# A change to a kernel

A Trainium2 kernel in raw Bass. Each change is traced through the code before it is run; then its result is given, and at the end why.

## The inputs

The reference program's inputs, by name, type and shape:

~~~text
L0_attn_x: float32 [4, 1024, 128]
L0_attn_w_qkv: float32 [128, 16, 192]
L0_attn_w_out: float32 [16, 64, 128]
L0_ffn_attention_mask: float32 [4, 1, 512, 512]
L0_ffn_position_ids: int32 [4, 512]
L0_ffn_router_w: float32 [128, 1]
L0_ffn_router_b: float32 [1]
L0_ffn_wq: float32 [128, 128]
L0_ffn_wk: float32 [128, 128]
L0_ffn_wv: float32 [128, 128]
L0_ffn_wo: float32 [128, 128]
L0_ffn_w1: float32 [128, 512]
L0_ffn_w2: float32 [512, 128]
L0_ffn_ln1: float32 [128]
L0_ffn_ln2: float32 [128]
L0_c: float32 [4, 128]
L0_wmod: float32 [128, 768]
L1_attn_Wq: float32 [128, 128]
L1_attn_bq: float32 [128]
L1_attn_Wk: float32 [128, 128]
L1_attn_bk: float32 [128]
L1_attn_Wv: float32 [128, 128]
L1_attn_bv: float32 [128]
L1_attn_Wo: float32 [128, 128]
L1_attn_bo: float32 [128]
L1_ffn_router_w: float32 [8, 128]
L1_ffn_expert_weights: float32 [8, 128, 128]
L1_c: float32 [4, 128]
L1_wmod: float32 [128, 768]
~~~

## The kernel

This version passes the check below. Parts that the changes do not touch are left out, as marked.

~~~python
from contextlib import ExitStack
import numpy as np
import concourse.bass as bass
from concourse import mybir
from concourse.alu_op_type import AluOpType as ALU
ACT = mybir.ActivationFunctionType
AX = mybir.AxisListType.X
F32 = mybir.dt.float32
BF16 = mybir.dt.bfloat16
I32 = mybir.dt.int32
P = 128
D = 128
B = 4
S = 1024
T = S // P
HALF = S // 2
# ... lines 17 to 26 left out
E = 8
# ... lines 28 to 38 left out
NP = H // 2
# ... lines 40 to 65 left out
UNITS = NG * C
UI = 32
NI1 = UNITS * UI
US = UI // 2
STEPS1 = UNITS * US
LEAD = 24
# ... lines 72 to 90 left out
def uses_of_pairs1(b):
    order = []
    for k in range(-LEAD, STEPS1):
        if k + LEAD < STEPS1:
            order.append(("max", k + LEAD))
        if k + LEAD in ROWS_AT:
            order.append(("row", ROWS_AT[k + LEAD]))
        if k in CTX_AT:
            order.append(("ctx", CTX_AT[k]))
        if k in OUT_AT and b + 1 < B:
            order.append(("out", OUT_AT[k]))
        for step in LATE_STEPS[b].get(k, ()) if b in LATE_STEPS else ():
            if step[0][0] != "~":
# ... lines 104 to 110 stand in the diff
            "o_s", "o_sT", "wo0", "~h2", "hn2", "w1f", "w2f", "sct0", "sct1"]
PREP = ["~lnc_a", "~lnc_b", "lnc0", "lnc1", "pj0", "pj1", "rt0", "rt1", "pj2", "pj3", "rt2", "rt3", "v1_0", "v1_1", "~split"]
VALUES1 = ["v1_0", "v1_1"]
LNA = ["~lna_a", "~lna_b", "lna0", "lna1"]
NSLOT = NP * NI
def prep_of(b):
    return PREP if b < B - 1 else ["~" + s if s in VALUES1 else s for s in PREP]
# ... lines 118 to 135 stand in the diff
    first, last = (12, 82) if a == 1 else (1, 82)
    for n, step in enumerate(steps):
        slots[first + n * (last - first) // len(steps)].append(step)
# ... lines 139 to 144 left out
    if a >= 2:
        slots[0].insert(0, ("ctx7", a - 2))
    for c in range(C):
# ... lines 148 to 155 stand in the diff
        if step[0][0] != "~":
            k = first + n * (last - first) // banked
            n += 1
            at.setdefault(k, []).append(step)
# ... lines 160 to 166 stand in the diff
def side_order():
    order = chain_of(-1)
    for a in range(B):
        for steps in SLOT_STEPS[a]:
# ... lines 171 to 177 stand in the diff
def shape_constants():
# ... lines 179 to 219 left out
def adaln_kernel(nc, i, out):
# ... lines 221 to 224 left out
    with ExitStack() as ctx:
# ... lines 226 to 237 left out
        ones_bf = sb("ones_bf", [P, P], BF16)
# ... lines 239 to 261 left out
        experts = stage[:, S:2 * S].rearrange("p (e d) -> p e d", e=E)
        xs3 = [sb(f"x_b{n}", [P, T, D]) for n in range(3)]
        h_room = sb("h", [P, T, D + 2])
        h, extra = h_room[:, :, 0:D], h_room[:, :, D:D + 2]
        hTs = [sb(f"hT{n}", [P, S]) for n in range(2)]
        mod0 = [sb(f"mod0{n}", [P, 4, D]) for n in range(2)]
        mod1 = sb("mod1", [P, 2, D])
# ... lines 269 to 279 left out
        q_bf = sb("q_bf", [P, S], BF16)
# ... lines 281 to 360 left out
        lg = sb("lg", [P, T, E])
# ... lines 362 to 367 left out
        coef = sb("coef", [P, T, E])
# ... lines 369 to 371 left out
        banks = [ctx.enter_context(nc.psum_tensor(f"banks{n}", [P, 2, HALF], F32)) for n in range(4)]
        bank = [banks[n // 2][:, n % 2, :] for n in range(8)]
# ... lines 374 to 396 left out
        def sem(name):
            return sems[name]
        def filled(eng, step):
            side.of(step)
            eng.wait_ge(sem("side_mm"), SIDE[step] + 1)
        def read_out(eng, step):
            eng.wait_ge(sem("side_out"), SIDE[step] + 1)
        def stacks_loaded(eng, count):
            for g in range(NG):
                eng.wait_ge(sem(f"stacks{g}"), 16 * LOADS1 * count)
# ... lines 407 to 413 left out
        def _(sp):
# ... lines 415 to 417 left out
            def load_x(b):
                sp.dma_start(xs3[b % 3][:, :, :], i["L0_attn_x"][b, :, :].rearrange("(t p) d -> p t d", p=P)).then_inc(sem(f"x_in{b % 3}"), 16)
            w_pairs = i["L0_attn_w_qkv"].rearrange("e (p h) n -> p e h n", h=2)
            def load_weights(n):
                if n:
                    sp.wait_ge(sem("qk_proj"), 4 * n)
                    sp.wait_ge(sem("v_proj"), 2 * n)
                for k in range(2):
                    sp.dma_start(w_qk[k][:, :].rearrange("e (h d) -> e h d", h=2), w_pairs[n % NP, :, :, k * HD0:(k + 1) * HD0]).then_inc(sem("w_pair"), 16)
                sp.dma_start(w_v[:, :].rearrange("e (h d) -> e h d", h=2), w_pairs[n % NP, :, :, 2 * HD0:]).then_inc(sem("w_pair"), 16)
# ... lines 428 to 465 left out
            def inverses_load(n):
# ... lines 467 to 469 left out
                if n >= 2 * NP and n % NP == 0:
                    filled(sp, ("ctx7", n // NP - 2))
                rows = inv_dram[n].rearrange("(s c) m -> s (c m)", c=C)
                for s in range(2):
                    sp.dma_start(inv_bc[s * HD0:(s + 1) * HD0, :], rows[s:s + 1, :].broadcast_to([HD0, S])).then_inc(sem("inv_loaded"), 16)
            def tables_free(b):
# ... lines 476 to 484 stand in the diff
                    sp.wait_ge(sem("x_final"), T // 2 * m + r + 1)
                    sp.dma_start(out[m, 2 * r * P:2 * (r + 1) * P, :].rearrange("(k p) d -> p k d", p=P), xs3[m % 3][:, 2 * r:2 * r + 2, :]).then_inc(sem("stored"), 16)
                yield MOE[-1]
            def mod_side(b):
                tables_free(b)
                if b:
                    for part in "ml":
                        sp.wait_ge(sem("scratch_k" + part), 16 * b)
                sp.dma_start(mask_in, i["L0_ffn_attention_mask"][b, 0, :, :].rearrange("(c p) n -> p c n", p=P)).then_inc(sem("mask_in"), 16)
                sp.dma_start(w1, i["L0_ffn_w1"]).then_inc(sem("w_ffn"), 16)
                sp.dma_start(w2, i["L0_ffn_w2"].rearrange("(c p) n -> p c n", p=P)).then_inc(sem("w_ffn"), 16)
# ... lines 496 to 503 stand in the diff
                n = "qk".index(a)
                sp.wait_ge(sem("split_" + part), 4 * b + 2 * n + 2)
                if b:
                    stacks_loaded(sp, b)
                sp.dma_start(scratch[a][part], split[a][part]).then_inc(sem(f"scratch_{a}{part}"), 16)
            def prep_side(b):
                for s in prep_of(b):
                    if s[-4:] == "v1_0":
                        split_out(b, "q", "h")
                    if s == "~split":
                        for a, part in ("qm", "ql", "kh", "km", "kl"):
                            split_out(b, a, part)
                    yield s
            def stack_group(b, g):
# ... lines 518 to 530 left out
                for a, dst in (("k", ks[g]), ("q", qs[g])):
                    for part in "hml":
                        sp.wait_ge(sem(f"scratch_{a}{part}"), 16 * (b + 1))
                        for row, *parts in TERMS:
                            if parts["qk".index(a)] == part:
                                src = scratch[a][part].rearrange("(g a d) t -> a d g t", a=2, d=HD)
# ... lines 537 to 544 left out
            def lna_side(b):
                if b >= 3:
                    sp.wait_ge(sem("stored"), 64 * (b - 2))
                    load_x(b)
                for s in LNA:
# ... lines 550 to 568 stand in the diff
                    n = NP * a + p
                    for k in range(NI):
# ... lines 571 to 580 left out
                        if k == 6 and n + 2 < PAIRS and (p + 1 < NP or a == 0):
                            load_weights(n + 2)
                        if a and p == NP - 1 and k == 1:
                            stack_group(a - 1, 0)
                        for s, of in SLOT_STEPS[a][p * NI + k]:
                            if s not in ("den", "ctx7") and s[:2] != "op":
                                assert next(steps) == s
                assert next(steps, None) is None
# ... lines 589 to 594 stand in the diff
                    inverses_store(last)
# ... lines 596 to 605 stand in the diff
                sp.dma_start(ones_bf_dram[:, g, :], k_bf[0:2, :]).then_inc(sem("setup_ones"), 16)
# ... lines 607 to 622 stand in the diff
        def _(pool):
# ... lines 624 to 630 left out
            pool.memset(q_bf[0:K_ALL - K_ST, :], 0.0).then_inc(sem("setup_ones"), 1)
            for count, (ap, value) in enumerate(fills):
                set_once(count, ap, value)
            def cast_queries(n):
# ... lines 635 to 637 left out
                for c in range(C):
                    cols = slice(c * HALF, (c + 1) * HALF)
# ... lines 640 to 642 left out
                    pool.tensor_copy(q_bf[:, cols], qT[q][:, cols]).then_inc(sem("qb_cast"), 1)
# ... lines 644 to 651 left out
            def add_up(n, m):
                c, j, lo = EXP_ITEMS[m]
                if j:
# ... lines 655 to 660 left out
                    pool.tensor_tensor(sv, sv, ring0[SLOT[m]][:, :, 0:HALF - lo], ALU.add).then_inc(sem("added"), 1)
# ... lines 662 to 689 left out
        def _(pe):
            def mm(dst, lhsT, rhs, start=True, stop=True):
                return pe.matmul(dst, lhsT, rhs, start=start, stop=stop)
# ... lines 693 to 706 left out
            def project(n, k):
                hT = hTs[n // NP % 2]
                if k == 0:
                    pe.wait_ge(sem("w_pair"), 48 * (n + 1))
                for c in range(C):
# ... lines 712 to 715 left out
                    mm(bank[6 + c][:, :], w_qk[k][:, :], hT[:, c * HALF:(c + 1) * HALF]).then_inc(sem("qk_proj"), 1)
            def project_v(n):
                hT = hTs[n // NP % 2]
# ... lines 719 to 813 left out
            def mod0_side(b):
# ... lines 815 to 821 stand in the diff
                    transposes((f"ctxT{c}", m), ctx1s[m], "ctx1", (UNITS - 1) * (m + 1), c)
                    yield f"ctxT{c}"
                for c in range(C):
                    side_free((f"wo1_{c}", m))
                    for t in range(4 * c, 4 * c + 4):
# ... lines 827 to 832 stand in the diff
                    transposes((f"lnd{c}", m), h, "ln_d_h", T * m + 4 * (c + 1), c)
                    yield f"lnd{c}"
                side_free(("lg", m))
                for t in range(T):
                    last = mm(side[:, t * E:(t + 1) * E], hT[:, t * P:(t + 1) * P], router1[:, :])
                last.then_inc(sem("side_mm"), 1)
                yield "lg"
                for s in ("~lg", "~best1", "~best2", "~coef"):
                    yield s
                pe.wait_ge(sem("w_moe"), 16 * min(m + 1, B - 1))
                for n in range(2 * T):
                    t, a = divmod(n, 2)
                    side_free((f"ex{n}", m))
                    mm(side[:, :], hT[:, t * P:(t + 1) * P], experts[:, 4 * a:4 * a + 4, :].rearrange("p e d -> p (e d)")).then_inc(sem("side_mm"), 1)
                    yield f"ex{n}"
                yield "~moe"
            def mod_side(b, hT):
# ... lines 850 to 854 left out
                for c in range(C):
                    side_free((f"w{c}", b))
                    mm(side[:, :], router0_rep[:, :], hT[:, c * HALF:(c + 1) * HALF]).then_inc(sem("side_mm"), 1)
# ... lines 858 to 980 left out
            def prep_side(b, hT):
                yield "~lnc_a"
                yield "~lnc_b"
                for c in range(C):
                    transposes((f"lnc{c}", b), h, "ln_c_h", T * b + 4 * (c + 1), c)
                    yield f"lnc{c}"
                def project1(k):
                    n, c = divmod(k, C)
                    side_free((f"pj{k}", b))
                    mm(side[:, :], attn_w[:, n, :], hT[:, c * HALF:(c + 1) * HALF]).then_inc(sem("side_mm"), 1)
                    return f"pj{k}"
                def rotate1(k):
                    n, c = divmod(k, C)
                    side_free((f"rt{k}", b))
                    mm(side[:, :], const("rot1"), qk_f[:, n, c * HALF:(c + 1) * HALF]).then_inc(sem("side_mm"), 1)
                    return f"rt{k}"
                for n in range(2):
                    for k in range(2):
                        yield project1(2 * n + k)
                    for k in range(2):
                        yield rotate1(2 * n + k)
                if b < B - 1:
                    yield from values_side(b, hT)
                else:
                    yield "~v1_0"
                    yield "~v1_1"
                yield "~split"
            def values_side(b, hT):
                for c in range(C):
                    side_free((f"v1_{c}", b))
                    for t in range(4 * c, 4 * c + 4):
                        last = mm(side[:, (t % 4) * P:(t % 4 + 1) * P], hT[:, t * P:(t + 1) * P], attn_w[:, 2, :])
                    last.then_inc(sem("side_mm"), 1)
                    yield f"v1_{c}"
            def lna_side(b):
                yield "~lna_a"
                yield "~lna_b"
                for c in range(C):
                    transposes((f"lna{c}", b), h, "ln_a_h", T * b + 4 * (c + 1), c)
                    yield f"lna{c}"
# ... lines 1021 to 1038 stand in the diff
                elif step[0][:2] == "op":
                    project_out(step)
                elif step[0] == "ctx7":
# ... lines 1042 to 1044 left out
            def pair_free1(b, what, of):
                n = USE1[b][what, of]
                if n < 2:
                    pe.wait_ge(sem("row_max"), NI * min(PAIRS, NP * (b + 2)))
                    pe.wait_ge(sem("mrow_evac"), 2 * min(PAIRS, NP * (b + 2)))
                    if b:
                        pe.wait_ge(sem("row_max1"), STEPS1 * b)
                        pe.wait_ge(sem("ctx1"), (UNITS - 1) * b)
                else:
                    used, by = USES1[b][n - 2]
                    if used == "max":
                        pe.wait_ge(sem("row_max1"), STEPS1 * b + by + 1)
# ... lines 1057 to 1084 left out
            def st1_item(b, n):
# ... lines 1086 to 1101 left out
                mm(bank[ST1_BANK[n % 3]][:, :], ks[u // C][rows, a // 2, j * P:(j + 1) * P], qs[u // C][rows, a // 2, (u % C) * HALF:(u % C + 1) * HALF]).then_inc(sem("st1_mm"), 1)
# ... lines 1103 to 1148 left out
            def first_pair(n, k):
                if k < 2:
                    if k == 0 and n:
                        pe.wait_ge(sem("row_max1"), STEPS1 * (n // NP - 1))
# ... lines 1153 to 1163 left out
            def pair(n, nxt, steps, lead):
                a, p = divmod(n, NP)
                for m in range(NI):
# ... lines 1167 to 1178 left out
                    if nxt:
                        for k in NEXT_MAX_AT.get(m, ())[1:]:
                            max_item(n + 1, k)
                        if m in PROJECT_AT:
                            if p == NP - 1 and m == min(PROJECT_AT):
                                read_out(pe, ("lna1", a + 1))
# ... lines 1185 to 1190 left out
                        side_step(steps, step)
# ... lines 1192 to 1203 stand in the diff
            for a in range(B):
                steps = chain(a)
                for p in range(NP):
# ... lines 1207 to 1213 stand in the diff
                            first_pair(NP * (a + 1), k - FIRST_PAIR_AT)
                    pv1_items(a - 1, STEPS1 // 2 - 1)
# ... lines 1216 to 1227 stand in the diff
            act.activation(c_den[:, :, :], c_raw[:, :, :], ACT.Exp, scale=-1.0).then_inc(sem("setup_c_exp"), 1)
# ... lines 1229 to 1232 left out
            def queries(n):
                for c in range(C):
                    act.wait_ge(sem("qk_proj"), 4 * n + c + 1)
                    copy(qT[n % 2][:, c * HALF:(c + 1) * HALF], bank[6 + c][:, :]).then_inc(sem("q_evac"), 1)
            def values(n):
                for c in range(C):
                    act.wait_ge(sem("v_proj"), 2 * n + c + 1)
                    copy(v0[n % 2][:, 4 * c:4 * c + 4, :], bank[6 + c][:, :].rearrange("p (t d) -> p t d", t=4)).then_inc(sem("v_evac"), 1)
            def max_rows(n, c):
                act.wait_ge(sem("mrow_mm"), 2 * n + c + 1)
                copy(m_row[n % 2][:, c * HALF:(c + 1) * HALF], bank[ROW_BANK[c]][:, :]).then_inc(sem("mrow_evac"), 1)
# ... lines 1244 to 1248 left out
            def exp_item(n, m):
# ... lines 1250 to 1258 left out
                else:
# ... lines 1260 to 1263 left out
                    dst = ring0[SLOT[m]][:, :, 0:HALF - lo]
                act.activation(dst, banks[1][:, :, lo:HALF], ACT.Exp, scale=SCALE0).then_inc(sem("expd"), 1)
            def turned(step, hT, l, b, c, shift, scale1):
                filled(act, step)
                act.activation(hT[:, c * HALF:(c + 1) * HALF], side[:, :], ACT.Identity,
                               bias=mod_col[:, l, shift, b:b + 1], scale=mod_col[:, l, scale1, b:b + 1]).then_inc(sem("side_out"), 1)
            def mod0_side(b):
                filled(act, ("mod0", b))
# ... lines 1272 to 1279 stand in the diff
                yield "mod1"
                for c in range(C):
# ... lines 1282 to 1289 stand in the diff
                yield "lg"
                act.wait_ge(sem("lg_sub"), m + 1)
                act.activation(lg[:, :, :], lg[:, :, :], ACT.Exp).then_inc(sem("lg_exp"), 1)
# ... lines 1293 to 1299 stand in the diff
                        act.wait_ge(sem("moe"), T * m + t - 3)
                    filled(act, (f"ex{n}", m))
                    for e in range(4 * a, 4 * a + 4):
                        bias = bias_tok[:, t:t + 1] if e == 0 else 0.0
                        ins = act.activation(prod[:, t % 4, e, :], side[:, (e % 4) * D:(e % 4 + 1) * D], ACT.Identity, bias=bias, scale=coef[:, t, e:e + 1])
                    ins.then_inc(sem("side_out"), 1)
                    yield f"ex{n}"
                yield "~moe"
            def mod_side(b, hT):
                yield "~lnb_a"
                yield "~lnb_b"
# ... lines 1311 to 1318 stand in the diff
                    yield f"w{c}"
                for s in MOD_ATTN[MOD_ATTN.index("~wcol"):MOD_ATTN.index("pickT0")]:
                    yield s
                for c in range(C):
                    filled(act, (f"pickT{c}", b))
                    copy(pickT[:, c * HALF:(c + 1) * HALF], side[:, :]).then_inc(sem("side_out"), 1)
# ... lines 1325 to 1377 left out
            def prep_side(b, hT):
                yield "~lnc_a"
                yield "~lnc_b"
                for c in range(C):
                    turned((f"lnc{c}", b), hT, 1, b, c, 0, 1)
                    yield f"lnc{c}"
                def keep(k):
                    n, c = divmod(k, C)
                    filled(act, (f"pj{k}", b))
                    act.activation(qk_f[:, n, c * HALF:(c + 1) * HALF], side[:, :], ACT.Identity, bias=qk_bias[:, n:n + 1]).then_inc(sem("side_out"), 1)
                def part(k, which):
                    n, c = divmod(k, C)
                    act.wait_ge(sem("rope1" if which == "h" else "rest1"), 4 * b + k + 1)
                    copy(split["qk"[n]][which][:, c * HALF:(c + 1) * HALF], qk_f[:, n, c * HALF:(c + 1) * HALF]).then_inc(sem("split_" + which), 1)
                if b:
                    stacks_loaded(act, b)
                for k in range(2):
                    keep(k)
                    yield f"pj{k}"
                yield "rt0"
                part(0, "h")
                yield "rt1"
                keep(2)
                part(1, "h")
                part(0, "m")
                yield "pj2"
                keep(3)
                part(1, "m")
                yield "pj3"
                yield "rt2"
                part(2, "h")
                yield "rt3"
                part(3, "h")
                part(2, "m")
                yield "v1_0" if b < B - 1 else "~v1_0"
                part(3, "m")
                yield "v1_1" if b < B - 1 else "~v1_1"
                yield "~split"
            def lna_side(b, hT):
                yield "~lna_a"
                yield "~lna_b"
                for c in range(C):
                    turned((f"lna{c}", b), hT, 0, b, c, 0, 1)
                    yield f"lna{c}"
# ... lines 1422 to 1439 stand in the diff
                elif step[0] == "ctx7" or step[0][:2] == "op":
# ... lines 1441 to 1443 left out
            def max_rows1(b, u):
                act.wait_ge(sem("mrow1_mm"), UNITS * b + u + 1)
                qs, _ = stacks1(b)
                src = banks[(0, 3)[USE1[b]["row", u] % 2]]
                for par in range(2):
                    r = par * HM + M_ROW
                    copy(qs[u // C][r:r + 2, :, (u % C) * HALF:(u % C + 1) * HALF], src[r:r + 2, :, :]).then_inc(sem("mrow1"), 1)
            def o1_raw(b, u):
# ... lines 1452 to 1456 left out
                elif u == 0:
                    filled(act, ("ctx7", b - 1))
                copy(o_raw[u % C], bank[4][:, :]).then_inc(sem("o1_raw"), 1)
            def step1(b, k, steps=None):
                for n in range(2 * k, 2 * k + 2):
                    if n >= 0:
# ... lines 1463 to 1472 left out
                        act.activation(ring1[n % 8], bank[ST1_BANK[n % 3]][:, :], ACT.Exp, scale=SCALE).then_inc(sem("expd1"), 1)
# ... lines 1474 to 1487 left out
            def pair(n, nxt, steps, lead):
                a, p = divmod(n, NP)
                for m in range(NI):
# ... lines 1491 to 1502 left out
                            side_step(steps, step)
# ... lines 1504 to 1513 stand in the diff
                steps = chain(a)
# ... lines 1515 to 1518 left out
                if a:
# ... lines 1520 to 1526 stand in the diff
                            first_pair(NP * (a + 1), k - FIRST_PAIR_AT)
                    o1_raw(a - 1, UNITS - 1)
                    if a - 1 in LATE_STEPS:
# ... lines 1530 to 1541 stand in the diff
            def link(ins, s="dve_chain"):
# ... lines 1543 to 1549 left out
            dve.memset(ones_bf[:, :], 1.0).then_inc(sem("setup_masks"), 1)
# ... lines 1551 to 1621 left out
            def keys(n):
                for c in range(C):
                    dve.wait_ge(sem("qk_proj"), 4 * n + 2 + c + 1)
                    dve.tensor_copy(kT[n % 2][:, c * HALF:(c + 1) * HALF], bank[6 + c][:, :]).then_inc(sem("k_evac"), 1)
# ... lines 1626 to 1635 left out
            def contexts(n, c):
# ... lines 1637 to 1645 left out
                dve.tensor_copy(oT[n % OSLOTS][:, c * HALF:(c + 1) * HALF], bank[4][:, :]).then_inc(sem("o_out"), 1)
# ... lines 1647 to 1651 left out
            def add_out(step):
# ... lines 1653 to 1656 left out
                residual(xs3[a % 3], c, side[:, :], mod0[a % 2][:, 0, :]).then_inc(sem("side_out"), 1)
            def mod0_side(b):
                yield "mod0"
                read_out(dve, ("mod0", b))
                m = mod0[b % 2]
# ... lines 1662 to 1668 stand in the diff
                gates(mod1, mod1[:, :, :])
                yield "ctxT0"
                yield "ctxT1"
                for c in range(C):
                    filled(dve, (f"wo1_{c}", m))
# ... lines 1674 to 1683 stand in the diff
                yield "lnd0"
                yield "lnd1"
# ... lines 1686 to 1689 left out
                filled(dve, ("lg", m))
                dve.tensor_copy(lg[:, :, :], side[:, 0:T * E].rearrange("p (t e) -> p t e", t=T)).then_inc(sem("side_out"), 1)
                read_out(dve, ("lg", m))
                link(dve.reduce_max(m1[:, :], lg[:, :, :], AX))
                tt(lg[:, :, :], lg[:, :, :], over_e(m1[:, :]), ALU.subtract).then_inc(sem("lg_sub"), 1)
                yield "lg"
                yield "~lg"
# ... lines 1697 to 1703 left out
                link(dve.reduce_sum(m2[:, :], lg[:, :, :], AX))
                link(dve.reciprocal(m2[:, :], m2[:, :]))
                link(tt(lg[:, :, :], lg[:, :, :], over_e(m2[:, :]), ALU.mult))
# ... lines 1707 to 1717 left out
                tt(bias_tok[:, :], nvar[:, :], e1[:, :], ALU.mult).then_inc(sem("coef"), 1)
# ... lines 1719 to 1722 left out
                tt(coef[:, :, :], oh1[:, :, :], oh2[:, :, :], ALU.add).then_inc(sem("coef"), 1)
                yield "~coef"
                def gather_up(t):
                    read_out(dve, (f"ex{2 * t + 1}", m))
                    dve.tensor_reduce(moe[:, t, :], prod[:, t % 4, :, :].rearrange("p e d -> p d e"), AX, ALU.add).then_inc(sem("moe"), 1)
                for n in range(2 * T):
                    if n >= 3 and n % 2 == 1:
                        gather_up(n // 2 - 1)
                    yield f"ex{n}"
                gather_up(T - 1)
                dve.wait_ge(sem("moe"), T * (m + 1))
                for r in range(T // 2):
                    two = slice(2 * r, 2 * r + 2)
                    link(tt(moe[:, two, :], moe[:, two, :], mod1[:, 1, :].unsqueeze(1).to_broadcast([P, 2, D]), ALU.mult))
                    tt(x[:, two, :], x[:, two, :], moe[:, two, :], ALU.add).then_inc(sem("x_final"), 1)
                yield "~moe"
            def mod_side(b):
                x = xs3[b % 3]
                m0 = mod0[b % 2]
# ... lines 1742 to 1749 stand in the diff
                normal(x, 1, "ln_b_h")
# ... lines 1751 to 1762 left out
                dve.wait_ge(sem("w_col"), T * (b + 1))
# ... lines 1764 to 1770 stand in the diff
                    dve.tensor_scalar(larger[t], w_row[:, t * P:], w_col[:, t:t + 1], None, ALU.is_gt, ALU.add, accum_out=cnt[:, t, 0:1]).then_inc(sem("larger"), 1)
# ... lines 1772 to 1897 left out
            def values1(b, c):
                filled(dve, (f"v1_{c}", b))
                tt(v1[:, 4 * c:4 * c + 4, :, 0:HD], side[:, :].rearrange("p (t h d) -> p t h d", t=4, h=H),
                   vo_bias[:, 0, :].rearrange("p (h d) -> p h d", h=H).unsqueeze(1).to_broadcast([P, 4, H, HD]), ALU.add).then_inc(sem("side_out"), 1)
            def prep_side(b):
# ... lines 1903 to 1924 left out
                def rest1(k, part):
# ... lines 1926 to 1928 left out
                    dve.wait_ge(sem("split_" + part), 4 * b + k + 1)
# ... lines 1930 to 1952 left out
                if b < B - 1:
                    values1(b, 1)
# ... lines 1955 to 1959 left out
            def lna_side(b):
                x = xs3[b % 3]
                dve.wait_ge(sem(f"x_in{b % 3}"), 16 * (b // 3 + 1))
                statistics(x)
                yield "~lna_a"
                scales()
                if b >= 2:
                    filled(dve, ("lnc1", b - 2))
                elif b:
                    filled(dve, ("lna1", b - 1))
                normal(x, 0, "ln_a_h")
                yield "~lna_b"
                normal(x, 1, "ln_a_h")
                yield "lna0"
# ... lines 1974 to 1993 stand in the diff
# ... lines 1994 to 1996 left out
            def final_max1(b, u):
                four = slice(4 * (u % C), 4 * (u % C) + 4)
                dve.wait_ge(sem("row_max1"), STEPS1 * b + US * (u + 1))
# ... lines 2000 to 2022 left out
            def add_out1(b, c):
                dve.wait_ge(sem("out_mm"), 2 * b + c + 1)
                residual(xs3[(b + 1) % 3], c, banks[(0, 3)[USE1[b]["out", c] % 2]][:, 0, :], mod0[(b + 1) % 2][:, 0, :]).then_inc(sem("res_a"), 1)
# ... lines 2026 to 2052 left out
            def pair(n, nxt, steps, lead):
                a, p = divmod(n, NP)
                for m in range(NI):
# ... lines 2056 to 2073 left out
                        side_step(steps, step)
# ... lines 2075 to 2084 stand in the diff
                steps = chain(a)
# ... lines 2086 to 2092 stand in the diff
                            invert(NP * (a + 1) - 1)
# ... lines 2094 to 2104 stand in the diff
        "L1_ffn_router_w", "L1_ffn_expert_weights", "L1_c", "L1_wmod"]
def kernel(**inputs):
    import numpy as _np
    import concourse.bacc as _bacc
    from concourse import mybir as _mybir
    from concourse.bass_utils import run_bass_kernel_spmd as _run
# ... lines 2111 to 2120 left out
~~~

## The check

Each version is built for the chip and then run in the instruction-level simulator with its race detector on. The run must end, and the outputs must be finite and agree with the reference within bounds. A version can fail by a data race, a semaphore race, a deadlock, NaN or inf, wrong values, a read of memory that it has not written, or a refusal by the build. The simulator fills memory that was never written with NaN and refuses most reads of bytes that still belong to an earlier tile.

## Change 1, to the kernel above

~~~diff
--- before.py
+++ after.py
@@ -104,7 +104,8 @@
                 order.append(("side", step))
     return order
 MOD0 = ["mod0", "~gates0"]
-MOE = (["mod1", "ctxT0", "ctxT1", "wo1_0", "wo1_1", "~lnd_a", "~lnd_b", "lnd0", "lnd1", "lg", "~lg", "~best1", "~best2", "~coef"]
+ADD1 = ["mod1", "ctxT0", "ctxT1", "wo1_0", "wo1_1"]
+MOE = (["~lnd_a", "~lnd_b", "lnd0", "lnd1", "lg", "~lg", "~best1", "~best2", "~coef"]
        + [f"ex{n}" for n in range(2 * T)] + ["~moe"])
 MOD_ATTN = ["~lnb_a", "~lnb_b", "lnb0", "lnb1", "w0", "w1", "~wcol", "~larger0", "~larger1", "nb", "~sel", "thr", "slots", "~pick", "gather", "idx",
             "pickT0", "pickT1", "maskrows", "hn1", "trig", "qkv", "rot0", "msel", "~kdiag", "sc0", "sc1", "pT0", "sc2", "pT1", "sc3", "pT2", "pT3",
@@ -118,18 +119,22 @@
 def chain_of(a):
     steps = []
     if 2 <= a < B:
-        steps += [(s, a - 2) for s in MOE]
+        steps += [(s, a - 2) for s in ADD1]
     if 0 <= a < B:
         steps += [(s, a) for s in MOD0]
-    if 1 <= a <= B:
-        steps += [(s, a - 1) for s in MOD_ATTN + prep_of(a - 1)]
-    if a == B + 1:
-        steps += [(s, B - 1) for s in VALUES1]
-    if a > B:
-        steps += [(s, a - 3) for s in MOE]
-    if a + 1 < B:
+    if 1 <= a < B:
+        steps += [(s, a - 1) for s in MOD_ATTN + PREP]
+    if a + 1 < B - 1:
         steps += [(s, a + 1) for s in LNA]
     return steps
+def late_chain_of(b):
+    if b == B:
+        return [(s, B - 1) for s in ADD1 + MOE]
+    if b == B - 1:
+        return [(s, b) for s in VALUES1] + [(s, b - 1) for s in ADD1 + MOE]
+    if b == B - 2:
+        return [(s, b - 1) for s in MOE] + [(s, b + 1) for s in MOD_ATTN + prep_of(b + 1)]
+    return [(s, b - 1) for s in MOE] + [(s, b + 2) for s in LNA]
 def slots_of(a):
     steps = chain_of(a)
     slots = [[] for _ in range(NSLOT)]
@@ -148,8 +153,7 @@
         slots[5 * NI + 7 + c].append((f"op0_{c}", a))
     return slots
 SLOT_STEPS = [slots_of(a) for a in range(B)]
-def late_steps_of(a, first, last):
-    steps = chain_of(a)
+def spread(steps, first, last):
     banked = sum(step[0][0] != "~" for step in steps)
     at, n, k = {}, 0, first
     for step in steps:
@@ -160,7 +164,13 @@
         else:
             at.setdefault(k + 1 if n else k, []).append(step)
     return at
-LATE_STEPS = {B - 2: late_steps_of(B, 29, STEPS1 - 1), B - 1: late_steps_of(B + 1, 1 - LEAD, 90)}
+def late_steps_of(b):
+    steps = late_chain_of(b)
+    if b == B - 1:
+        return spread(steps, 1 - LEAD, 90)
+    cut, first, last = (len(MOE), 29, STEPS1 - 1) if b == B - 2 else (len(MOE), 97, 113)
+    return {**spread(steps[:cut], -1, first - 1 if b == B - 2 else 84), **spread(steps[cut:], first, last)}
+LATE_STEPS = {b: late_steps_of(b) for b in range(1, B)}
 USES1 = [uses_of_pairs1(b) for b in range(B)]
 USE1 = [{use: n for n, use in enumerate(order)} for order in USES1]
 LATE_IN = {step: b for b in LATE_STEPS for steps in LATE_STEPS[b].values() for step in steps if step[0][0] != "~"}
@@ -171,7 +181,9 @@
             order += steps
         if a:
             order.append(("den", NP * a + NP - 1))
-    order += chain_of(B) + [("ctx7", B - 2)] + chain_of(B + 1) + [("ctx7", B - 1)] + chain_of(B + 2)
+        if 1 < a:
+            order += late_chain_of(a - 1)
+    order += [("ctx7", B - 2)] + late_chain_of(B - 1) + [("ctx7", B - 1)] + late_chain_of(B)
     return [step for step in order if step[0][0] != "~"]
 SIDE = {step: n for n, step in enumerate(side_order())}
 assert len(SIDE) == len(side_order())
@@ -476,9 +488,6 @@
                 if b:
                     sp.wait_ge(sem("rope1"), 4 * b)
             def moe_side(m):
-                if m < B - 1:
-                    tables_free(m + 1 if m < B - 2 else B)
-                    sp.dma_start(experts, i["L1_ffn_expert_weights"].rearrange("e h o -> h e o")).then_inc(sem("w_moe"), 16)
                 for s in MOE[:-1]:
                     yield s
                 for r in range(T // 2):
@@ -496,8 +505,8 @@
                 for s in MOD_ATTN:
                     if s == "sct0":
                         filled(sp, ("w2f", b))
-                        if b >= 1:
-                            filled(sp, (f"ex{2 * T - 1}", min(b - 1, B - 3)))
+                        if b >= 2:
+                            filled(sp, (f"ex{2 * T - 1}", b - 2))
                         sp.dma_start(stage[:, :], rope_dram[:]).then_inc(sem("w_rope"), 16)
                     yield s
             def split_out(b, a, part):
@@ -550,19 +559,26 @@
                     yield s
             def chain(a):
                 if 2 <= a < B:
-                    yield from moe_side(a - 2)
+                    yield from ADD1
                 if 0 <= a < B:
                     for s in MOD0:
                         yield s
-                if 1 <= a <= B:
+                if 1 <= a < B:
                     yield from mod_side(a - 1)
                     yield from prep_side(a - 1)
-                if a == B + 1:
+                if a + 1 < B - 1:
+                    yield from lna_side(a + 1)
+            def late_chain(b):
+                if b == B - 1:
                     yield from VALUES1
-                if a > B:
-                    yield from moe_side(a - 3)
-                if a + 1 < B:
-                    yield from lna_side(a + 1)
+                if b >= B - 1:
+                    yield from ADD1
+                yield from moe_side(b - 1)
+                if b == B - 2:
+                    yield from mod_side(B - 1)
+                    yield from prep_side(B - 1)
+                if b < B - 2:
+                    yield from lna_side(b + 2)
             def first_attention(a):
                 steps = chain(a)
                 for p in range(NP):
@@ -589,6 +605,9 @@
             def second_attention(b):
                 last = NP * (b + 2) - 1
                 if b < B - 1:
+                    if b:
+                        tables_free(b + 1)
+                        sp.dma_start(experts, i["L1_ffn_expert_weights"].rearrange("e h o -> h e o")).then_inc(sem("w_moe"), 16)
                     sums_store(last)
                     stack_group(b, 1)
                     sums_load(last)
@@ -596,10 +615,8 @@
                     inverses_load(last)
                     for g in (2, 3):
                         stack_group(b, g)
-                    if b + 2 < B:
-                        load_weights(last + 2)
-            def straight(a):
-                for _ in chain(a):
+            def straight(steps):
+                for _ in steps:
                     pass
             sp.wait_ge(sem("setup_ones"), 2)
             for g in range(2):
@@ -607,16 +624,19 @@
                 sp.dma_start(zeros_bf_dram[:, g, :], q_bf[0:K_ALL - K_ST, :]).then_inc(sem("setup_ones"), 16)
             sp.wait_ge(sem("setup_ones"), SETUP_ROWS)
             load_weights(1)
-            straight(-1)
+            straight(chain(-1))
             for a in range(B):
                 first_attention(a)
                 if a:
                     second_attention(a - 1)
-            straight(B)
+                if a >= 2:
+                    straight(late_chain(a - 1))
+                if 1 <= a < B - 1:
+                    load_weights(NP * (a + 1) + 1)
             for g in range(NG):
                 stack_group(B - 1, g)
-            straight(B + 1)
-            straight(B + 2)
+            straight(late_chain(B - 1))
+            straight(late_chain(B))
             sp.wait_ge(sem("stored"), 64 * B)
         N_SETUP_LOADS = 16 * len(SETUP_LOADS)
         @block.gpsimd
@@ -815,7 +835,7 @@
                 mod_rows(("mod0", b), 0, b, slice(0, 4))
                 yield "mod0"
                 yield "~gates0"
-            def moe_side(m, hT):
+            def add1_side(m):
                 mod_rows(("mod1", m), 1, m, slice(4, 6))
                 yield "mod1"
                 for c in range(C):
@@ -827,6 +847,7 @@
                         last = mm(side[:, (t % 4) * P:(t % 4 + 1) * P], ctxT[:, t * P:(t + 1) * P], attn_w[:, 3, :])
                     last.then_inc(sem("side_mm"), 1)
                     yield f"wo1_{c}"
+            def moe_side(m, hT):
                 yield "~lnd_a"
                 yield "~lnd_b"
                 for c in range(C):
@@ -1021,18 +1042,25 @@
             def chain(a):
                 hT = hTs[(a + 1) % 2]
                 if 2 <= a < B:
-                    yield from moe_side(a - 2, hT)
+                    yield from add1_side(a - 2)
                 if 0 <= a < B:
                     yield from mod0_side(a)
-                if 1 <= a <= B:
+                if 1 <= a < B:
                     yield from mod_side(a - 1, hT)
                     yield from prep_side(a - 1, hT)
-                if a == B + 1:
-                    yield from values_side(B - 1, hTs[a % 2])
-                if a > B:
-                    yield from moe_side(a - 3, hT)
-                if a + 1 < B:
+                if a + 1 < B - 1:
                     yield from lna_side(a + 1)
+            def late_chain(b):
+                if b == B - 1:
+                    yield from values_side(b, hTs[b % 2])
+                if b >= B - 1:
+                    yield from add1_side(b - 1)
+                yield from moe_side(b - 1, hTs[(b - 1) % 2])
+                if b == B - 2:
+                    yield from mod_side(B - 1, hTs[(B - 1) % 2])
+                    yield from prep_side(B - 1, hTs[(B - 1) % 2])
+                if b < B - 2:
+                    yield from lna_side(b + 2)
             def side_step(steps, step):
                 if step[0] == "den":
                     sums(step[1])
@@ -1192,12 +1220,11 @@
                     if lead:
                         for k in B_LEAD.get(m, ()):
                             step1(a - 1, k)
-            def straight(a):
-                for _ in chain(a):
-                    if a > B:
-                        for _ in range(3):
-                            mm(bank[6][:, :], ones_bf[:, :], q_bf[:, 0:HALF])
-            straight(-1)
+            def straight(steps, filler=False):
+                for _ in steps:
+                    for _ in range(3 if filler else 0):
+                        mm(bank[6][:, :], ones_bf[:, :], q_bf[:, 0:HALF])
+            straight(chain(-1))
             for k in range(FIRST_STEPS):
                 first_pair(0, k)
             st_item(0, 0)
@@ -1207,7 +1234,7 @@
                     pair(NP * a + p, p + 1 < NP or a == 0, steps, p == NP - 1 and a > 0)
                 if a:
                     sums(NP * (a + 1) - 1)
-                    steps = chain(B)
+                    steps = late_chain(a - 1) if a >= 2 else None
                     for k in range(-1, STEPS1):
                         step1(a - 1, k, steps)
                         if a + 1 < B and k >= FIRST_PAIR_AT:
@@ -1216,12 +1243,12 @@
                     if a + 1 < B:
                         st_item(NP * (a + 1), 0)
             ctx_last(B - 2)
-            steps = chain(B + 1)
+            steps = late_chain(B - 1)
             for k in range(-LEAD, STEPS1):
                 step1(B - 1, k, steps)
             pv1_items(B - 1, STEPS1 // 2 - 1)
             ctx_last(B - 1)
-            straight(B + 2)
+            straight(late_chain(B), filler=True)
         @block.scalar
         def _(act):
             act.wait_ge(sem("setup_loads"), N_SETUP_LOADS)
@@ -1272,8 +1299,8 @@
                 copy(mod0[b % 2][:, :, :].rearrange("p a d -> p (a d)"), side[:, :]).then_inc(sem("side_out"), 1)
                 yield "mod0"
                 yield "~gates0"
-            def moe_side(m, hT):
-                if m == B - 1:
+            def add1_side(m):
+                if m:
                     act.wait_ge(sem("x_final"), T // 2 * m)
                 filled(act, ("mod1", m))
                 copy(mod1[:, :, :].rearrange("p a d -> p (a d)"), side[:, 0:2 * D]).then_inc(sem("side_out"), 1)
@@ -1282,8 +1309,11 @@
                     filled(act, (f"ctxT{c}", m))
                     copy(ctxT[:, c * HALF:(c + 1) * HALF], side[:, :]).then_inc(sem("side_out"), 1)
                     yield f"ctxT{c}"
-                for s in ("wo1_0", "wo1_1", "~lnd_a", "~lnd_b"):
-                    yield s
+                yield "wo1_0"
+                yield "wo1_1"
+            def moe_side(m, hT):
+                yield "~lnd_a"
+                yield "~lnd_b"
                 for c in range(C):
                     turned((f"lnd{c}", m), hT, 1, m, c, 3, 4)
                     yield f"lnd{c}"
@@ -1293,7 +1323,8 @@
                 for s in ("~lg", "~best1", "~best2", "~coef"):
                     yield s
                 act.wait_ge(sem("coef"), 2 * (m + 1))
-                stacks_loaded(act, m + 1 if m < B - 2 else B)
+                for part in ("qh", "qm", "ql", "kh"):
+                    act.wait_ge(sem("scratch_" + part), 16 * min(m + 2, B))
                 for n in range(2 * T):
                     t, a = divmod(n, 2)
                     if t >= 4:
@@ -1311,8 +1342,8 @@
                 for c in range(C):
                     turned((f"lnb{c}", b), hT, 0, b, c, 3, 4)
                     yield f"lnb{c}"
-                if b:
-                    act.wait_ge(sem("x_final"), T // 2 * min(b, B - 2))
+                if b >= 2:
+                    act.wait_ge(sem("x_final"), T // 2 * (b - 1))
                 for c in range(C):
                     filled(act, (f"w{c}", b))
                     act.activation(w_row[:, c * HALF:(c + 1) * HALF], side[:, :], ACT.Identity, bias=router0_b[:, 0:1]).then_inc(sem("side_out"), 1)
@@ -1422,18 +1453,25 @@
             def chain(a):
                 hT = hTs[(a + 1) % 2]
                 if 2 <= a < B:
-                    yield from moe_side(a - 2, hT)
+                    yield from add1_side(a - 2)
                 if 0 <= a < B:
                     yield from mod0_side(a)
-                if 1 <= a <= B:
+                if 1 <= a < B:
                     yield from mod_side(a - 1, hT)
                     yield from prep_side(a - 1, hT)
-                if a == B + 1:
+                if a + 1 < B - 1:
+                    yield from lna_side(a + 1, hT)
+            def late_chain(b):
+                if b == B - 1:
                     yield from VALUES1
-                if a > B:
-                    yield from moe_side(a - 3, hT)
-                if a + 1 < B:
-                    yield from lna_side(a + 1, hT)
+                if b >= B - 1:
+                    yield from add1_side(b - 1)
+                yield from moe_side(b - 1, hTs[(b - 1) % 2])
+                if b == B - 2:
+                    yield from mod_side(B - 1, hTs[(B - 1) % 2])
+                    yield from prep_side(B - 1, hTs[(B - 1) % 2])
+                if b < B - 2:
+                    yield from lna_side(b + 2, hTs[b % 2])
             def side_step(steps, step):
                 if step[0] == "den":
                     sums_out(step[1])
@@ -1504,10 +1542,10 @@
                     if lead:
                         for k in B_LEAD.get(m - 1, ()):
                             step1(a - 1, k)
-            def straight(a):
-                for _ in chain(a):
+            def straight(steps):
+                for _ in steps:
                     pass
-            straight(-1)
+            straight(chain(-1))
             for k in range(FIRST_STEPS):
                 first_pair(0, k)
             for a in range(B):
@@ -1520,7 +1558,7 @@
                     for k in B_LEAD[NI - 1]:
                         step1(a - 1, k)
                     sums_out(NP * (a + 1) - 1)
-                    steps = chain(B)
+                    steps = late_chain(a - 1) if a >= 2 else None
                     for k in range(-1, STEPS1):
                         step1(a - 1, k, steps)
                         if a + 1 < B and k >= FIRST_PAIR_AT:
@@ -1530,12 +1568,12 @@
                         for step in LATE_STEPS[a - 1].get(STEPS1 - 1, ()):
                             side_step(steps, step)
                         assert next(steps, None) is None
-            steps = chain(B + 1)
+            steps = late_chain(B - 1)
             for k in range(-LEAD, STEPS1):
                 step1(B - 1, k, steps)
             assert next(steps, None) is None
             o1_raw(B - 1, UNITS - 1)
-            straight(B + 2)
+            straight(late_chain(B))
         @block.vector
         def _(dve):
             links = {}
@@ -1662,7 +1700,7 @@
                 gates(m, m[:, 0::3, :])
                 dve.tensor_scalar(m[:, 2, :], m[:, 2, :], 1.0, None, ALU.add).then_inc(sem("gates0"), 1)
                 yield "~gates0"
-            def moe_side(m):
+            def add1_side(m):
                 x = xs3[m % 3]
                 yield "mod1"
                 read_out(dve, ("mod1", m))
@@ -1674,10 +1712,12 @@
                     residual(x, c, side[:, :], mod1[:, 0, :], bias=vo_bias[:, 1, :]).then_inc(sem("side_out"), 1)
                     read_out(dve, (f"wo1_{c}", m))
                     yield f"wo1_{c}"
+            def moe_side(m):
+                x = xs3[m % 3]
                 statistics(x)
                 yield "~lnd_a"
                 scales()
-                filled(dve, ("lna1", m + 2) if m + 2 < B else ("lnc1", B - 1))
+                filled(dve, ("lnc1", min(m + 1, B - 1)))
                 normal(x, 0, "ln_d_h")
                 yield "~lnd_b"
                 normal(x, 1, "ln_d_h")
@@ -1742,8 +1782,8 @@
                 statistics(x)
                 yield "~lnb_a"
                 scales()
-                if b >= 1:
-                    filled(dve, ("lnd1", min(b - 1, B - 3)))
+                if b >= 2:
+                    filled(dve, ("lnd1", b - 2))
                 filled(dve, ("lna1", b + 1 if b + 1 < B else b))
                 normal(x, 0, "ln_b_h")
                 yield "~lnb_b"
@@ -1764,7 +1804,7 @@
                 link(dve.tensor_copy(extra[:, :, 0], w_col[:, :]))
                 link(dve.tensor_copy(extra[:, :, 1], const("row")))
                 yield "~wcol"
-                if b == B - 1:
+                if b:
                     for part in ("qh", "qm", "ql", "kh"):
                         dve.wait_ge(sem("scratch_" + part), 16 * b)
                 for t in range(T):
@@ -1974,20 +2014,27 @@
                 yield "lna1"
             def chain(a):
                 if 2 <= a < B:
-                    yield from moe_side(a - 2)
+                    yield from add1_side(a - 2)
                 if 0 <= a < B:
                     yield from mod0_side(a)
-                if 1 <= a <= B:
+                if 1 <= a < B:
                     yield from mod_side(a - 1)
                     yield from prep_side(a - 1)
-                if a == B + 1:
+                if a + 1 < B - 1:
+                    yield from lna_side(a + 1)
+            def late_chain(b):
+                if b == B - 1:
                     for c in range(C):
-                        values1(B - 1, c)
+                        values1(b, c)
                         yield f"v1_{c}"
-                if a > B:
-                    yield from moe_side(a - 3)
-                if a + 1 < B:
-                    yield from lna_side(a + 1)
+                if b >= B - 1:
+                    yield from add1_side(b - 1)
+                yield from moe_side(b - 1)
+                if b == B - 2:
+                    yield from mod_side(B - 1)
+                    yield from prep_side(B - 1)
+                if b < B - 2:
+                    yield from lna_side(b + 2)
             def row_max1(b, m):
                 u, t, g, c = max_item1(m)
                 dve.wait_ge(sem("s1_mm"), STEPS1 * b + m + 1)
@@ -2075,10 +2122,10 @@
                     if lead:
                         for k in B_LEAD.get(m, ()):
                             step1(a - 1, k)
-            def straight(a):
-                for _ in chain(a):
+            def straight(steps):
+                for _ in steps:
                     pass
-            straight(-1)
+            straight(chain(-1))
             for k in range(FIRST_STEPS):
                 first_pair(0, k)
             for a in range(B):
@@ -2086,7 +2133,7 @@
                 for p in range(NP):
                     pair(NP * a + p, p + 1 < NP or a == 0, steps, p == NP - 1 and a > 0)
                 if a:
-                    steps = chain(B)
+                    steps = late_chain(a - 1) if a >= 2 else None
                     for k in range(-1, STEPS1):
                         step1(a - 1, k, steps)
                         if k == 4:
@@ -2094,11 +2141,11 @@
                         if a + 1 < B and k >= FIRST_PAIR_AT:
                             first_pair(NP * (a + 1), k - FIRST_PAIR_AT)
             ctx_last(B - 2)
-            steps = chain(B + 1)
+            steps = late_chain(B - 1)
             for k in range(-LEAD, STEPS1):
                 step1(B - 1, k, steps)
             ctx_last(B - 1)
-            straight(B + 2)
+            straight(late_chain(B))
 _INS = ["L0_attn_x", "L0_attn_w_qkv", "L0_attn_w_out", "L0_ffn_attention_mask", "L0_ffn_position_ids", "L0_ffn_router_w", "L0_ffn_router_b",
         "L0_ffn_wq", "L0_ffn_wk", "L0_ffn_wv", "L0_ffn_wo", "L0_ffn_w1", "L0_ffn_w2", "L0_ffn_ln1", "L0_ffn_ln2", "L0_c", "L0_wmod",
         "L1_attn_Wq", "L1_attn_bq", "L1_attn_Wk", "L1_attn_bk", "L1_attn_Wv", "L1_attn_bv", "L1_attn_Wo", "L1_attn_bo",
~~~

### Trace

1. Hunks in order.
 - Step lists: `MOE` splits into `ADD1` and `MOE`. `chain_of` shrinks, and `late_chain_of(b)` holds what runs beside second attention b.
 - `LATE_STEPS` now covers b = 1..3, built by `spread`. `side_order` inserts the late chains.
 - SP: the `experts` load with its `w_moe` increment leaves `moe_side` and enters `second_attention`. The wait before the `sct0` load is re-indexed. `load_weights(last + 2)` moves to the main loop, and `late_chain` is added.
 - PE, ACT, DVE: `moe_side` splits into `add1_side` and `moe_side`. hT parities and waits on `x_final`, `scratch_*`, `lnd1` and `lnc1` are changed.

2. Which batch runs where? B = 4.
 - `chain_of(2)` has ADD1(0), and `chain_of(3)` has ADD1(1).
 - Late 1 is MOE(0) + LNA(3). Late 2 is MOE(1) + MOD_ATTN(3) + prep(3).
 - Late 3 is VALUES1(3) + ADD1(2) + MOE(2). Late 4 is ADD1(3) + MOE(3).
 - LNA(0..2) stay in chains -1, 0 and 1. Every batch has each list once, so `assert len(SIDE) == len(side_order())` has no duplicate to catch.

3. Do the two halves of a `spread` merge lose keys? For b = 2 the first half starts at -1 with last 28. Banked keys stay at 27 or below and a "~" key at 28 or below, while the second half starts at 29. For b = 1 the first half ends by 84, and LNA(3) sits at 97 and 105. No key is shared, so the dict merge drops nothing. On ACT, `assert next(steps, None) is None` for late 1 follows an exhausted generator.

4. hT parity.
 - MOE(0) writes `hTs[(b - 1) % 2]` = hTs[0] after first attention 2, whose projections read hTs[0] earlier on PE. The ACT write waits on `filled` of the later transposes, and the Trainium skill's TensorE page says matmuls start and complete in program order.
 - LNA(3) writes `hTs[b % 2]` = hTs[1], which batch 3 reads.
 - MOE(1) and mod(3) use hTs[1] in turn. MOE(2) uses hTs[0], and VALUES1(3) reads hTs[1]. The parities agree.

5. Is `h` overwritten before its transposes are done?
 - MOE(0) waits on `("lnc1", 1)`, the last user in chain 2. MOE(1) waits on `("lnc1", 2)` and MOE(2) on `("lnc1", 3)`.
 - LNA(3) waits only on `("lnc1", 1)`, although lnd1(0) now comes between. Before it, DVE passed `filled(dve, ("lg", m))` for m = 0, which PE signals after lnd1(0). That wait orders it.
 - mod_side(2) waits on lnd1(0) and lna1(3), and mod_side(3) on lnd1(1). Both name the users that precede them.

6. xs3[0] serves batches 0 and 3. SP runs `moe_side(0)`, whose four stores bring `stored` to 64, then `lna_side(3)` waits for 64 * (3 - 2) = 64 and loads. DVE waits `x_in0` >= 32. MOE(0) reaches "~moe" by step 84, before LNA at 97, so DVE's wait can be met.

7. mod1 and prod. In `add1_side`, ACT waits `x_final` >= 4m before replacing mod1. For m = 1 that is MOE(0)'s four increments, made in late 1 before chain 3. For prod, ACT waits `scratch_*` >= 16 * min(m + 2, 4) = 32, 48, 64, 64. SP's split stores for batches 1, 2 and 3 come in chain 2, chain 3 and late 2, each ahead of its MOE. In mod_side(2), ACT waits `x_final` >= 4, after MOE(0)'s reads of prod.

8. `load_weights(NP * (a + 1) + 1)` for a = 1, 2: old `last + 2` with last = NP * (b + 2) - 1 and b = a - 1 is the same number, for the same two values. It now follows `late_chain(1)` at a = 2. First-pair projections of batch 3 need lna1(3), whose load SP has already issued. The value of FIRST_PAIR_AT is left out, so its position against key 105 stays open.

9. The expert weights. Consumer on PE, unchanged: `pe.wait_ge(sem("w_moe"), 16 * min(m + 1, B - 1))`, so m = 0, 1, 2, 3 need 16, 32, 48, 48. The old producer ran under `if m < B - 1` in `moe_side`, for m = 0, 1, 2: three loads, total 48, exactly the last wait. The new producer is in `second_attention`, under `if b < B - 1:` and `if b:`.

10. How often does it run? The caller is `for a in range(B)` with `if a: second_attention(a - 1)`, so b = 0, 1, 2. b = 0 skips it, b = 1 brings w_moe to 16, and b = 2 brings it to 32. `second_attention(3)` is never called, and its guard would refuse b = 3 anyway.

11. Does the tail make up the third? After the loop SP does `stack_group(B - 1, g)`, `straight(late_chain(B - 1))`, `straight(late_chain(B))` and `sp.wait_ge(sem("stored"), 64 * B)`. `late_chain(3)` yields VALUES1, ADD1 and `moe_side(2)`, which now only yields steps and stores. Some SP lines are left out, but the diff does not touch them. With three old loads matching 16, 32, 48, an extra unseen load would have let the earlier waits pass early.

12. A third load is needed for the data too. In late 2, mod_side(3) reaches `sct0` and loads `rope_dram` into `stage[:, :]`, which covers `experts = stage[:, S:2 * S]`. So the weights of MOE(1) are gone before MOE(2).

13. Following it through:
 - In late 3, PE passes VALUES1(3), ADD1(2), lnd and lg of batch 2, then waits for `w_moe` >= 48 with the semaphore at 32.
 - ACT stops at `filled(act, ("ex0", 2))` or on second-attention scores that PE no longer produces, and DVE likewise.
 - SP is at `x_final` for m = 2, which DVE never raises. SP alone issues the load and has none left. Nothing can move.

14. Are there earlier faults? The load at b = 1 follows `tables_free(2)`, whose printed wait is `rope1` >= 8, after prep(1). At b = 2 the count is 12, after prep(2). mod_side(3)'s `sct0` load waits for ex15 of batch 1. Nothing earlier breaks in the printed lines.

15. Forecast: the reordered buffers appear ordered, but the third expert load was lost in the move. PE's wait for 48 can never be met on any schedule, so a hang at MOE(2) in the last second attention is expected. A race in an unseen alias is only possible and ranks below it.

Verdict before the run: it deadlocks (chance of passing: 4 in 100).

### Result

The version deadlocked.

~~~text
DeadlockException: Deadlock detected!
simulate(): machine quiescent with 12 timeline(s) still parked — deadlock:
  Core 0: PE is stuck at I-17732 (EventSemaphore, just before kernel.py:712): w_moe (Sem112) is 32 and must be >= 48. Everything found on this core that adds to it has run; SP I-1063 (DMACopy, kernel.py:610) is the last in program order.
  Core 0: ACT is stuck at I-24233 (Activation, kernel.py:1335): side_mm (Sem108) is 293 and must be >= 294. PE I-17733 (Matmult, kernel.py:712) would add 1, but comes 1 instruction after I-17732, where PE is stuck; 40 more instructions would add to it.
  Core 0: PL is stuck at I-30461 (EventSemaphore, just after kernel.py:686): barrier_Pool_Activation_PE_DVE_SP_gather (Sem96) is 0 and must be >= 4. ACT I-30452 (Drain, just after kernel.py:1335) would add 1, but comes 604 instru
~~~

## Trying a fix

Steps 9 to 13 found this fault. PE I-17732 is the wait for `w_moe` >= 48 at 32, and SP I-1063 is the second and last experts load. ACT's `side_mm` wait, 293 against 294, only follows. The third load needs `tables_free(B)` first, so it fits ahead of SP's `late_chain(B - 1)`.

~~~diff
--- before.py
+++ after.py
@@ -636,4 +636,6 @@
             for g in range(NG):
                 stack_group(B - 1, g)
+            tables_free(B)
+            sp.dma_start(experts, i["L1_ffn_expert_weights"].rearrange("e h o -> h e o")).then_inc(sem("w_moe"), 16)
             straight(late_chain(B - 1))
             straight(late_chain(B))
~~~

The third load brings `w_moe` to 48, which serves batches 2 and 3. Its wait, `rope1` >= 16, is met by prep(3) in late 2, so the tables in `stage` are spent; the `sct0` load already waited for ex15 of batch 1. Order and wait match the passing version's third load. The remaining risk is a second fault in the last MoE batches, which the hang hid; their order is nearly unchanged, so it weighs little. Chance of passing: 88 in 100.

The patched version passed the check.

The patched version passed the check; it was not run on a chip. The run confirms that the load behind `tables_free(B)` cures the fault and that no second fault showed in the last MoE batches. Nothing of the change is given up. The load stands behind `stack_group(B - 1, g)`, where the passing version had it; parts of `stack_group` are left out.

## Why change 1 failed

The rule is that a wait needs as many increments as it counts, from the code and the message. Before the change, the load stood in `moe_side` under `if m < B - 1`, so every batch whose wait asks for a higher count brought its own increment. The loop bounds of `second_attention` give no such pairing. On a chip (not run) it would hang too: the Trainium skill's page on debugging hangs lists unsatisfiable semaphore waits as a usual cause.

The trace in hindsight. The forecast before the first run was right, by the true cause, and the pass of the patched version bears it out. Steps 9 to 11 decide it. Step 12 rightly adds that the data is gone too, which is why the cure must reload and not merely lower the wait. Step 1 is loose in "what runs beside second attention b": `late_chain_of(4)` has no second attention 4; it runs after second attention 3, by `straight(late_chain(B))`. The failing run settles the count and ACT's stop; its message is cut before any SP or DVE entry, so step 13 on those is likely only. Step 8 left FIRST_PAIR_AT open because its value is not printed, and the pass shows no hang from it. Step 11 reasoned past left-out SP lines; the message confirms it, as everything that adds has run.

To carry over. When a load and its increment move from a per-batch generator into a loop with other bounds, count the new trips against every wait on that semaphore, the last one included, and check whether the buffer is overwritten between uses.
